# A change to a kernel

A Trainium2 kernel in raw Bass. Each change is traced through the code before it is run; then its result is given, and at the end why.

## The inputs

The reference program's inputs, by name, type and shape:

~~~text
x: float32 [16, 128, 128]
ctx_1024: float32 [16, 128, 128]
g_xattn: float32 [2]
g_ffn: float32 [2]
L0_xattn_w_q: float32 [128, 128]
L0_xattn_b_q: float32 [128]
L0_xattn_w_k: float32 [128, 128]
L0_xattn_b_k: float32 [128]
L0_xattn_w_v: float32 [128, 128]
L0_xattn_b_v: float32 [128]
L0_xattn_w_o: float32 [128, 128]
L0_xattn_b_o: float32 [128]
L0_ffn_gate_w: float32 [128, 64]
L0_ffn_shared_gate_w: float32 [128, 1]
L0_ffn_shared_gate_up_w: float32 [128, 512]
L0_ffn_shared_down_w: float32 [256, 128]
L0_ffn_expert_gate_up_w: float32 [64, 128, 128]
L0_ffn_expert_down_w: float32 [64, 64, 128]
L1_xattn_Wq: float32 [128, 128]
L1_xattn_bq: float32 [128]
L1_xattn_Wk: float32 [128, 128]
L1_xattn_bk: float32 [128]
L1_xattn_Wv: float32 [128, 128]
L1_xattn_bv: float32 [128]
L1_xattn_Wo: float32 [128, 128]
L1_xattn_bo: float32 [128]
L1_ffn_W: float32 [128, 128]
L1_ffn_b: float32 [128]
L1_ffn_V_r: float32 [128, 32]
L1_ffn_C: float32 [128, 32]
~~~

## The kernel

This version passes the check below. Parts that the changes do not touch are left out, as marked.

~~~python
from contextlib import ExitStack
import numpy as np
import concourse.bass as bass
from concourse import mybir
F32 = mybir.dt.float32
F16 = mybir.dt.float16
BF16 = mybir.dt.bfloat16
I32 = mybir.dt.int32
I16 = mybir.dt.int16
ALU = mybir.AluOpType
ACT = mybir.ActivationFunctionType
AXX = mybir.AxisListType.X
P = 128
NB = 16
D = 128
# ... lines 16 to 20 left out
EXPERTS, TOPK, CAP = 64, 8, 64
FE = 64
FS = 256
SLOTS = EXPERTS * CAP
EG = 16
NG = EXPERTS // EG
DIG = 8
# ... lines 28 to 34 stand in the diff
    p = np.arange(P)
    c[:, C_ID:C_ID + P] = np.eye(P)
    c[:, C_TRI:C_TRI + P] = p[:, None] < p[None, :]
# ... lines 38 to 44 stand in the diff
def program(nc, x, ctx, consts, wqkvo, bcol, brow, gates, gate_w, sgu, sdown, egu, edown,
            ffn_wt, ffn_vt, ffn_ct, out):
    with ExitStack() as es:
        def sb(name, shape, dt=F32):
            return es.enter_context(nc.sbuf_tensor(name, shape, dt))
        def sem(name):
            return es.enter_context(nc.semaphore(name))
        bank = [es.enter_context(nc.psum_tensor(f"bank{i}", [P, 512], F32)) for i in range(8)]
        table = nc.dram_tensor("token_table", (T + 1, ROW), F32).ap()
        parts = nc.dram_tensor("expert_parts", (T * TOPK, D), F32).ap()
        X = sb("X", [P, NB, D])
        CON = sb("CON", [P, NCONST])
        W = sb("W", [P, 2, 4, D])
        BC = sb("BC", [P, 2, 3])
        WV = [W[:, layer, 2, :] for layer in range(2)]
        WV_slots = [bass.AP(v.tensor, v.offset + 16, [v.ap[0], [32, J], [-16, 2], [1, 16]]) for v in WV]
        NBO = 3 * D
# ... lines 62 to 72 left out
        DIGS = sb("DIGS", [P, NG, DIG, EG], I16)
        ident = CON[:, C_ID:C_ID + P]
# ... lines 75 to 77 left out
        HL = sb("HL", [P, 2, 2, P], F16)
        SEL = sb("SEL", [P, 2, 2, G, P], F16)
        QS = sb("QS", [P, 2, G, P], F16)
        STORE_A = sb("STORE_A", [P, 2048])
        STORE_B = sb("STORE_B", [P, 2048])
        KS = sb("KS", [P, 2, G, P], F16)
        VM = sb("VM", [P, 2, G, D])
        VM_p = VM[:, :, :, :].rearrange("p b g d -> p b (g d)")
        VM_blocks = [bass.AP(v.tensor, v.offset, [v.ap[0], [32, J], [D + DH, G], [1, DH]]) for v in (VM_p[:, 0, :], VM_p[:, 1, :])]
        NM = sb("NM", [P, G, J], BF16)
# ... lines 88 to 90 left out
        CT_den = bass.AP(CT_v.tensor, CT_v.offset - 16, [CT_v.ap[0], [64, 4], [48, 2], [1, 2]])
# ... lines 92 to 95 left out
        MV = sb("MV", [P, NB, 2])
        MV_now = sb("MV_now", [P, 2])
        RS3 = sb("RS3", [P, NB, 1])
        RS = RS3[:, :, 0]
        VE = sb("VE", [P, NB])
        TB = sb("TB", [P, NB, ROW])
        XNT = sb("XNT", [P, T])
# ... lines 103 to 109 stand in the diff
        LM = sb("LM", [P, NB, EXPERTS])
        MASK = sb("MASK", [P, NB, EXPERTS], BF16)
        POS = ROUTE[:, 1, :, :]
        COUNT = ROUTE[:, 2, :, :]
        SLOT3 = ROUTE[:, 3, :, :].rearrange("p n e -> p (n e)").bitcast(I16).rearrange("p (w n e) -> p w n e", w=2, n=NB)
        SLOT, HI = SLOT3[:, 0, :, :], SLOT3[:, 1, :, :]
        LOW = sb("LOW", [P, NB, EXPERTS], I16)
        TOP = sb("TOP", [P, NB, 8])
        SUMS = sb("SUMS", [P, NB])
# ... lines 119 to 141 stand in the diff
        MV_T = sb("MV_T", [P, 2, 2])
        VAR_T = sb("VAR_T", [P, 2, 1])
        RS_T = sb("RS_T", [P, 2, 1])
        minus_half = sb("minus_half", [P, NB])
        FIRST = sb("FIRST", [1, 1])
        NTOP = sb("NTOP", [P, NB])
        TOPX = sb("TOPX", [P, NB, TOPK])
        ZERO = PART[:, 0, :]
        WF = sb("WF", [P, D])
# ... lines 151 to 157 stand in the diff
        ld_w0, sel_zero, vm_zero, sel_set = sem("ld_w0"), sem("sel_zero"), sem("vm_zero"), sem("sel_set")
        cx_in = [sem("cx_in0"), sem("cx_in1")]
        const_set, dve_set, bias_mm, bias_set = sem("const_set"), sem("dve_set"), sem("bias_mm"), sem("bias_set")
        gates_done = sem("gates_done")
        max_mm, max_got, score_mm, exp_done, pv_mm = (sem(n) for n in ("max_mm", "max_got", "score_mm", "exp_done", "pv_mm"))
        xn_done, tr_mm, xc_done = sem("xn_done"), sem("tr_mm"), sem("xc_done")
        qk_mm, hi_done, split_done = sem("qk_mm"), sem("hi_done"), sem("split_done")
        qs_mm, q_stacked = sem("qs_mm"), sem("q_stacked")
        ks_mm, k_stacked = sem("ks_mm"), sem("k_stacked")
        v_mm, v_done = sem("v_mm"), sem("v_done")
        recip_done, ctx_done, o_mm, x_done, stat_done, mv_done = (
            sem(n) for n in ("recip_done", "ctx_done", "o_mm", "x_done", "stat_done", "mv_done"))
        ctx_turned, ctx_scaled = sem("ctx_turned"), sem("ctx_scaled")
        aggr_done = sem("aggr_done")
        zero_set, zero_st = sem("zero_set"), sem("zero_st")
        e_var, e_rs, e_xn, e_tr, e_xt = (sem(n) for n in ("e_var", "e_rs", "e_xn", "e_tr", "e_xt"))
        m_lg, m_lgc, m_top, m_exp, m_step, m_mask, m_less, m_inv = (
            sem(n) for n in ("m_lg", "m_lgc", "m_top", "m_exp", "m_step", "m_mask", "m_less", "m_inv"))
# ... lines 176 to 184 stand in the diff
        p_first, p_step, p_sum, p_x, p_stat, p_aggr, p_var, p_rs = (
            sem(n) for n in ("p_first", "p_step", "p_sum", "p_x", "p_stat", "p_aggr", "p_var", "p_rs"))
        f_mm, f_x = sem("f_mm"), sem("f_x")
        f_st = sem("f_st")
        x_v = x.rearrange("(n p) d -> p n d", p=P)
# ... lines 190 to 196 stand in the diff
            if isinstance(value, int) and value <= 0:
                return
            eng.wait_ge(semaphore, value)
        def over_batches(eng, layer, step, peeled=2):
# ... lines 201 to 210 left out
        def _(sp):
            sp.dma_start(X[:, 0:4, :], x_v[:, 0:4, :]).then_inc(ld_x[0], 16)
            sp.dma_start(CON[:, :], consts).then_inc(ld_con, 16)
            def ctx_tile(i, p, B, last):
                wait(sp, tr_mm, B - 1)
                b = i * 2 + p
                sp.dma_start(CXB[:, p, :], ctx_v[b, :, :]).then_inc(cx_in[p], 16)
            for p in range(2):
                ctx_tile(0, p, p, False)
            for m in range(1, 4):
                sp.dma_start(X[:, 4 * m:4 * m + 4, :], x_v[:, 4 * m:4 * m + 4, :]).then_inc(ld_x[m], 16)
            sp.dma_start(GW[:, :], gate_w).then_inc(ld_shared, 16)
            sp.dma_start(SGU[:, :], sgu).then_inc(ld_shared, 16)
            sp.dma_start(SD[:, :, :], sdown.rearrange("(c p) d -> p c d", p=P)).then_inc(ld_shared, 16)
            sp.wait_ge(zero_set, 2)
# ... lines 226 to 232 stand in the diff
                later_loads(b)
            with sp.Fori(1, NB // 2) as i:
                for p in range(2):
                    ctx_tile(i, p, i * 2 + p, False)
                    later_loads(i * 2 + p)
            rows_v = table[1:T + 1, :].rearrange("(n p) r -> p n r", p=P)
            sp.wait_ge(e_xn, 5)
            sp.dma_start(rows_v[:, :, 0:D], TB[:, :, 0:D]).then_inc(m_tabw, 16)
            sp.wait_ge(m_w, 1)
            sp.wait_ge(m_dest, 1)
            sp.dma_start(rows_v[:, :, D:ROW], TB[:, :, D:ROW]).then_inc(m_tabw, 16)
            for p in range(2):
                ctx_tile(0, p, NB + p, False)
            sp.wait_ge(y_st, 16 * CH)
            def parts_tile(i, p, n):
                sp.dma_start(PART[:, p, :], parts_v[i * 2 + p, :, :]).then_inc(p_in[p], 16)
            for n in range(4):
                sp.dma_start(PART[:, n, :], parts_v[n, :, :]).then_inc(p_in[n], 16)
            for p in range(2):
                ctx_tile(1, p, NB + 2 + p, False)
            for p in range(2):
                sp.wait_ge(p_first, p + 1)
# ... lines 255 to 257 left out
            with sp.Fori(3, NB // 2) as i:
                for p in range(2):
                    wait(sp, p_step, i * 4 + (2 * p - 7))
                    parts_tile(i, p, i * 2 + p)
                    ctx_tile(i, p, i * 2 + (NB + p), False)
            for m in range(4):
                sp.wait_ge(f_x, m + 1)
                sp.dma_start(out_v[m], OT[:, m, :, :]).then_inc(f_st, 16)
            sp.wait_ge(f_st, 64)
        @block.gpsimd
        def _(pool):
# ... lines 269 to 271 left out
            pool.memset(ones_b[:, :], 1.0).then_inc(const_set, 1)
# ... lines 273 to 278 left out
                row = 16 * (s < 2) + s % 2
                pool.memset(ones[:, :, :, row:row + 1], 1.0).then_inc(vm_zero, 1)
            pool.wait_ge(p_rs, 1)
# ... lines 282 to 288 stand in the diff
            rsqrt_of_variances(2, 4, 8)
            rsqrt_of_variances(3, 8, NB)
            rsqrt_of_variances(4, 0, 12)
# ... lines 292 to 294 left out
            pool.tensor_tensor(TB[:, :, D + EXPERTS:ROW], COUNT[:, :, :],
                               CON[:, C_TOK8:C_TOK8 + NB].rearrange("p (n o) -> p n o", o=1).to_broadcast([P, NB, EXPERTS]),
                               ALU.add).then_inc(m_dest, 1)
            pool.wait_ge(m_exp, 4)
            pool.wait_ge(m_inv, 1)
            pool.tensor_tensor(TB[:, :, D:D + EXPERTS], LM[:, :, :],
                               SUMS[:, :].rearrange("p (n o) -> p n o", o=1).to_broadcast([P, NB, EXPERTS]),
                               ALU.mult).then_inc(m_w, 1)
            pool.wait_ge(zero_st, 16 * (NB + 1))
            pool.wait_ge(m_tabw, 32)
            for g in range(NG):
                pool.wait_ge(m_idx, 1)
# ... lines 307 to 313 stand in the diff
                    c = g * DIG + s
                    pool.wait_ge(g_ys, 2 * g + s // 4 + 1)
                    pool.indirect_dma_start(parts[:, :], bass.IndirectOffsetOnAxis(ap=DST[:, c:c + 1], axis=0),
                                            YS[:, c, :], None, bounds_check=T * TOPK - 1,
                                            oob_is_err=False).then_inc(y_st, 16)
            def tile_sum(p, n, arrived):
                pool.wait_ge(p_in[p], arrived)
                wait(pool, p_sum, n - 2)
                pool.tensor_tensor(HALF[:, :], PART[:, p, 0:512], PART[:, p, 512:1024], ALU.add).then_inc(p_step, 1)
                pool.wait_ge(p_step, n * 2 - 3)
                pool.tensor_tensor(QUARTER[:, :], HALF[:, 0:256], HALF[:, 256:512], ALU.add).then_inc(p_step, 1)
                pool.wait_ge(p_step, n * 2 - 2)
                wait(pool, p_x, n - 1)
                pool.tensor_tensor(YSUM[:, p % 2, :], QUARTER[:, 0:128], QUARTER[:, 128:256], ALU.add).then_inc(p_sum, 1)
# ... lines 328 to 348 left out
        def _(pe):
# ... lines 350 to 363 left out
            def qk_project(layer, p, B):
                wait(pe, xc_done, B + 1)
                for which in range(2):
                    mm = pe.matmul(bank[7][:, which * D:(which + 1) * D], W[:, layer, which, :],
                                   XC[:, p, which * D:(which + 1) * D], start=True, stop=True)
                mm.then_inc(qk_mm, 1)
            def stack(which, done, o):
                for g in range(G):
                    for part in range(2):
                        mm = pe.matmul(bank[o][:, g * P:(g + 1) * P], SEL[:, which, part, g, :], HL[:, which, part, :],
# ... lines 374 to 387 left out
            def first_max_pass(B):
                wait(pe, q_stacked, B + 1)
                wait(pe, k_stacked, B + 1)
                for c in range(J):
                    for g in range(2):
                        mm = max_matmul(0, g, c)
                        if c == J - 1:
                            mm.then_inc(max_mm, 1)
            def max_and_scores(pm, hm, p, h, B):
                wait(pe, max_got, B * 4 + (2 * h + 2))
                wait(pe, exp_done, B * 4 + 2 * h)
                for c in range(J):
                    for u in range(2):
                        mm = max_matmul(pm, 2 * hm + u, c)
# ... lines 402 to 411 left out
            def subtract_max(p, h, B):
                for g in (2 * h, 2 * h + 1):
                    t = bank[2 + g % 2]
                    for c in range(J):
                        mm = pe.matmul(t[:, c * P:(c + 1) * P], NM[:, g, c:c + 1].to_broadcast([P, P]), negid_b[:, :],
                                       start=False, stop=(c == J - 1), skip_group_check=True)
                    mm.then_inc(score_mm, 1)
            def weighted(p, h, B):
# ... lines 420 to 423 left out
                for g in (2 * h, 2 * h + 1):
                    r, slot = g // 2, (g + 2) % G
                    for j in range(J):
                        mm = pe.matmul(bank[6][32 * j:32 * j + 32, r * P:(r + 1) * P], VM[:, p, slot, 32 * j:32 * j + 32],
# ... lines 428 to 434 left out
            def transposed_tiles(layer, m):
                pe.wait_ge(e_xn, 5 * layer + m + 1)
                wait(pe, e_xt, 4 * layer + m)
                for n in range(4):
                    if 4 * m + n == NB - 1:
                        pe.wait_ge(e_xn, 5 * layer + 5)
                    mm = pe.transpose(bank[4][:, n * P:(n + 1) * P], TB[:, 4 * m + n, 0:D], ident)
                mm.then_inc(e_tr, 1)
            def logits(m):
                pe.wait_ge(ld_shared, 48)
                pe.wait_ge(e_xt, m + 1)
                for n in range(4):
                    t = 4 * m + n
                    mm = pe.matmul(bank[m][:, n * 65:(n + 1) * 65], XNT[:, t * P:(t + 1) * P], GW[:, :],
                                   start=True, stop=True)
                mm.then_inc(m_lg, 1)
            def last_products(m):
                pe.wait_ge(e_xt, 4 + m + 1)
                for n in range(4):
# ... lines 454 to 456 left out
                    mm = pe.matmul(bank[m][:, n * P:(n + 1) * P], ones_b[:, :], B3[:, 2 * D:NBO],
# ... lines 458 to 460 left out
            def attention(layer):
# ... lines 462 to 480 left out
                def step(i, p, B, last):
# ... lines 482 to 484 left out
                    for h in range(2):
# ... lines 486 to 512 left out
                        else:
# ... lines 514 to 526 left out
                            if b == 1 and layer == 0:
                                pe.wait_ge(const_set, 4)
# ... lines 529 to 531 left out
                        elif b != 0:
# ... lines 533 to 535 left out
                o_project(layer, 0, B0 + NB - 2)
                next_products[layer](2)
                o_project(layer, 1, B0 + NB - 1)
# ... lines 539 to 545 stand in the diff
                for n in range(4):
                    for c in range(2):
                        mm = pe.matmul(bank[4][:, n * P:(n + 1) * P], HS[:, c, n * P:(n + 1) * P], SD[:, c, :],
                                       start=(c == 0), stop=(c == 1))
                mm.then_inc(h_dn, 1)
# ... lines 551 to 554 left out
            for t in range(7):
                pe.matmul(bank[6][:, (t + 1) * 64:512], ones_b[:, :], MASK[:, t:t + 1, :].to_broadcast([P, 7 - t, 64]),
# ... lines 557 to 560 left out
            for t in range(8):
                pe.matmul(bank[7][:, :], ones_b[:, :], MASK[:, t:t + 1, :].to_broadcast([P, 8, 64]),
                          start=(t == 0), stop=False)
            logits(3)
            def token_numbers(t):
                pe.wait_ge(m_hot, t + 1)
                for g in range(NG):
                    mm = pe.matmul(bank[5][:, g * P:(g + 1) * P], HOT[:, 0, t, g, :, :],
                                   HOT[:, 1, t, g, :, :], start=(t == 0 and g == 0),
                                   stop=(t == NB - 1), skip_group_check=True)
                return mm
# ... lines 572 to 575 left out
            for t in range(8, 15):
                pe.matmul(bank[7][:, (t - 7) * 64:512], ones_b[:, :], MASK[:, t:t + 1, :].to_broadcast([P, 15 - t, 64]),
                          start=False, stop=False)
            pe.matmul(bank[7][:, :], tri_b[:, :], chosen, start=False, stop=False)
            pe.matmul(bank[7][:, :], off_b[:, :], chosen, start=False, stop=True).then_inc(m_pos, 1)
# ... lines 581 to 625 stand in the diff
            shared_up(0, 1)
            pe.wait_ge(h_act, 1)
            shared_up(1, 0)
            shared_down(0)
            pe.wait_ge(h_sh, 1)
# ... lines 631 to 655 stand in the diff
            pe.wait_ge(h_act, 5)
            shared_down(2)
            shared_up(3, 0)
# ... lines 659 to 665 stand in the diff
            last_products(3)
        @block.scalar
        def _(act):
            act.dma_start(W[:, 0, :, :], wqkvo[:, 0, :, :]).then_inc(ld_w0, 16)
            act.dma_start(BC[:, :, :], bcol).then_inc(ld_w0, 16)
            act.wait_ge(const_set, 1)
            act.activation(FIRST[:, :], ones_b[0:1, 0:1], ACT.Tanh)
            act.dma_start(W[:, 1, :, :], wqkvo[:, 1, :, :]).then_inc(ld_w, 16)
            act.dma_start(GT[:, :], gates.rearrange("(a n) -> a n", a=1).to_broadcast([P, 4])).then_inc(ld_b, 16)
            act.dma_start(BR[:, :], brow.rearrange("(a n) -> a n", a=1).to_broadcast([P, NBO])).then_inc(ld_b, 16)
# ... lines 676 to 678 left out
            def transposed(p, B, o=4):
                wait(act, tr_mm, B + 1)
                wait(act, v_mm, B - 1)
                act.activation(XC[:, p, :], bank[o][:, 0:2 * D], ACT.Copy).then_inc(xc_done, 1)
            def values(p, B, o=5):
                wait(act, v_mm, B + 1)
                wait(act, pv_mm, B * 4 - 4)
                act.activation(VM_blocks[p], bank[o][:, 0:D].rearrange("p (j g d) -> p j g d", j=J, g=G),
                               ACT.Copy).then_inc(v_done, 1)
# ... lines 688 to 762 left out
            def logit_exponentials(m):
                act.wait_ge(m_top, m + 1)
                for t in range(4 * m, 4 * m + 4):
                    ins = act.activation(LM[:, t, :], LG[:, t, :], ACT.Exp, bias=NTOP[:, t:t + 1])
                ins.then_inc(m_exp, 1)
# ... lines 768 to 773 left out
            act.activation(SG[:, :], SG[:, :], ACT.Tanh, scale=0.5).then_inc(m_less, 1)
            for t in range(NB):
# ... lines 776 to 780 left out
                act.wait_ge(m_raw, t + 1)
                act.activation(HOT[:, 1, t, :, :, :], HOT[:, 1, t, :, :, :], ACT.Copy,
                               scale=CON[:, C_TOK + t:C_TOK + t + 1]).then_inc(m_hot, 1)
# ... lines 784 to 821 stand in the diff
            shared_tanh(3, 1)
            attention(1)
            transposed_tiles(1, 3)
        @block.vector
        def _(dve):
            def variances(lo, hi):
                dve.tensor_scalar(VE[:, lo:hi], MV[:, lo:hi, 1], EPS, None, ALU.add).then_inc(e_var, 1)
            def normalised(layer, i, p, B):
                wait(dve, tr_mm, B - 1)
                b = i * 2 + p
                if layer == 0:
                    mean, scale = MV[:, b, 0:1], RS3[:, b, :]
                else:
                    dve.wait_ge(p_rs, B + (2 - NB))
                    mean, scale = MV_T[:, p, 0:1], RS_T[:, p, :]
                dve.tensor_scalar(XN[:, p, :], X[:, b, :], mean, scale, ALU.subtract, ALU.mult).then_inc(xn_done, 1)
            def tile_add(i, p, n):
                wait(dve, p_sum, n - 1)
                b = i * 2 + p
                dve.scalar_tensor_tensor(out=X[:, b, :], in0=YSUM[:, p, :], scalar=1.0, in1=X[:, b, :],
                                         op0=ALU.mult, op1=ALU.add).then_inc(p_x, 1)
# ... lines 843 to 851 left out
            def tile_variance_out(p, n):
                dve.wait_ge(p_aggr, n + 1)
                dve.tensor_scalar(VAR_T[:, p, :], MV_T[:, p, 1:2], EPS, None, ALU.add).then_inc(p_var, 1)
# ... lines 855 to 868 left out
            for p in range(2):
                normalised(0, 0, p, p)
            dve.wait_ge(ld_con, 16)
# ... lines 872 to 879 stand in the diff
                for t in range(2):
                    for which, term in ((0, 2 * t + part), (1, 2 * part + t)):
# ... lines 882 to 887 stand in the diff
                dve.tensor_tensor(WF[:, :], bank[6][:, 2 * D:3 * D], FWT[:, :], ALU.add).then_inc(bias_set, 1)
                dve.tensor_tensor(BR[:, 0:2 * D], bank[6][:, 0:2 * D], BR[:, 0:2 * D], ALU.add).then_inc(bias_set, 1)
            def bias_high_part():
                dve.wait_ge(bias_set, 2)
                dve.tensor_copy(BR_part[:, 0, :], BR[:, :]).then_inc(dve_set, 1)
                dve.wait_ge(dve_set, 3)
                dve.tensor_tensor(BR_rest[:, :], BR[:, :], BR_part[:, 0, :], ALU.subtract).then_inc(dve_set, 1)
            def bias_middle_part():
                dve.wait_ge(dve_set, 4)
                dve.tensor_copy(BR_part[:, 1, :], BR_rest[:, :]).then_inc(dve_set, 1)
            def bias_low_part():
                dve.wait_ge(dve_set, 5)
                dve.tensor_tensor(BR[:, :], BR_rest[:, :], BR_part[:, 1, :], ALU.subtract).then_inc(dve_set, 1)
            def bias_rows():
                dve.wait_ge(const_set, 4)
                dve.tensor_copy(B3[0:1, 0:NBO], BR_part[0:1, 0, :])
                dve.tensor_copy(B3[32:33, 0:NBO], BR_part[32:33, 1, :])
                dve.wait_ge(dve_set, 6)
                dve.tensor_copy(B3[64:65, 0:NBO], BR[64:65, :]).then_inc(bias_set, 1)
            def maxima(g, B):
                wait(dve, score_mm, B * 4 + (g - 3))
                wait(dve, max_mm, B * 4 + (g + 1))
                dve.tensor_reduce(NM[:, g, :], bank[g % 2][:, :].rearrange("p (j k) -> p j k", j=J), AXX,
                                  ALU.max).then_inc(max_got, 1)
            def low_parts(layer, B):
                wait(dve, hi_done, B + 1)
                for which in range(2):
                    ins = dve.scalar_tensor_tensor(out=HL[:, which, 1, :], in0=bank[7][:, which * D:(which + 1) * D],
# ... lines 916 to 950 left out
            def link(ins):
                routing_steps[0] += 1
                ins.then_inc(m_step, 1)
                dve.wait_ge(m_step, routing_steps[0])
            def next_tiles(layer, m):
                dve.wait_ge(e_rs, 3 * layer + max(m - 2, 0) + 4)
                for t in range(4 * m, 4 * m + 4) if m < 3 else range(12, NB - 1) if m == 3 else range(NB - 1, NB):
                    ins = dve.tensor_scalar(TB[:, t, 0:D], X[:, t, :], MV[:, t, 0:1], RS[:, t:t + 1],
                                            ALU.subtract, ALU.mult)
                ins.then_inc(e_xn, 1)
            def best(m):
                c = slice(4 * m, 4 * m + 4)
                dve.wait_ge(m_lgc, m + 1)
                for t in range(4 * m, 4 * m + 4):
                    ins = dve.max(TOP[:, t, :], LG[:, t, :])
                link(ins)
                for t in range(4 * m, 4 * m + 4):
                    ins = dve.match_replace(POS[:, t, :], TOP[:, t, :], LG[:, t, :], -3.0e38)
# ... lines 969 to 1134 left out
            def one_hots(t):
                for w, digit in ((0, HI), (1, LOW)):
                    of_tile = digit[:, t, :].rearrange("p (g o e) -> p g o e", g=NG, o=1)
                    ins = dve.tensor_tensor(HOT[:, w, t, :, :, :], of_tile.to_broadcast([P, NG, DIG, EG]),
                                            DIGS[:, :, :, :], ALU.is_equal)
                ins.then_inc(m_raw, 1)
# ... lines 1141 to 1147 left out
            dve.tensor_tensor_scan(COUNT[:, :, :].rearrange(flat), MASK[:, :, :].rearrange(flat),
                                   MASK[:, :, :].rearrange(flat), 0.0, ALU.add, ALU.bypass).then_inc(m_scan, 1)
            dve.wait_ge(m_less, 1)
            dve.tensor_tensor(TOPX[:, :, :], TOP[:, :, :], TOP[:, :, 0:1].to_broadcast([P, NB, TOPK]),
                              ALU.subtract).then_inc(m_less, 1)
            slots(1)
            for t in range(8, NB):
                one_hots(t)
                if t == 9:
                    dve.wait_ge(m_less, 3)
                    link(dve.tensor_reduce(SUMS[:, :], TOPX[:, :, :], AXX, ALU.add))
                    link(dve.reciprocal(SUMS[:, :], SUMS[:, :]))
# ... lines 1160 to 1178 stand in the diff
                dve.tensor_tensor(SH[:, :, :], bank[4][:, :].rearrange("p (n d) -> p n d", n=4),
                                  SG[:, 4 * m:4 * m + 4].rearrange("p (n o) -> p n o", o=1).to_broadcast([P, 4, D]),
                                  ALU.mult).then_inc(h_sh, 1)
                dve.wait_ge(h_sh, m + 1)
# ... lines 1183 to 1229 stand in the diff
            shared_hidden(3, 0)
            shared_hidden(3, 1)
            shared_out(3)
            attention(1)
            last_out(2)
            last_out(3)
def kernel(x, ctx_1024, g_xattn, g_ffn, L0_xattn_w_q, L0_xattn_b_q, L0_xattn_w_k, L0_xattn_b_k, L0_xattn_w_v,
# ... lines 1237 to 1242 left out
    a = np.asarray
# ... lines 1244 to 1274 left out
~~~

## The check

Each version is built for the chip and then run in the instruction-level simulator with its race detector on. The run must end, and the outputs must be finite and agree with the reference within bounds. A version can fail by a data race, a semaphore race, a deadlock, NaN or inf, wrong values, a read of memory that it has not written, or a refusal by the build. The simulator fills memory that was never written with NaN and refuses most reads of bytes that still belong to an earlier tile.

## Change 1, to the kernel above

~~~diff
--- before.py
+++ after.py
@@ -28,7 +28,7 @@
 CH = NG * DIG
 ROW = 256
 EPS = 1e-5
-C_ID, C_TRI, C_QUAD, C_OWN, C_DIG, C_TOK, C_TOK8 = 0, 128, 256, 260, 276, 284, 300
+C_ID, C_TRI, C_QUAD, C_OWN, C_HIGH, C_TOK, C_TOK8 = 0, 128, 256, 260, 276, 284, 300
 NCONST = 316
 def shape_constants():
     c = np.zeros((P, NCONST), np.float32)
@@ -38,7 +38,7 @@
     for j in range(J):
         c[:, C_QUAD + j] = p // 32 == j
     c[:, C_OWN:C_OWN + EG] = p[:, None] % EG == np.arange(EG)[None, :]
-    c[:, C_DIG:C_DIG + DIG] = np.arange(DIG)
+    c[:, C_HIGH:C_HIGH + DIG] = p[:, None] // EG == np.arange(DIG)[None, :]
     c[:, C_TOK:C_TOK + NB] = p[:, None] + P * np.arange(NB)[None, :] + 1
     c[:, C_TOK8:C_TOK8 + NB] = TOPK * (p[:, None] + P * np.arange(NB)[None, :]) - TOPK * np.arange(NB)[None, :] - 1
     return c
@@ -103,7 +103,7 @@
         GW = sb("GW", [P, EXPERTS + 1])
         SGU = sb("SGU", [P, 2 * FS])
         SD = sb("SD", [P, 2, D])
-        EGU = sb("EGU", [P, EXPERTS, 2 * FE])
+        EGU = sb("EGU", [P, 2, EXPERTS, FE])
         ED = sb("ED", [P, EXPERTS // 2, D])
         ROUTE = sb("ROUTE", [P, 4, NB, EXPERTS])
         LG = ROUTE[:, 0, :, :]
@@ -119,23 +119,21 @@
         SG = sb("SG", [P, NB])
         HOT = BIG[:, :].bitcast(F16).rearrange("p (w n g s e) -> p w n g s e", w=2, n=NB, g=NG, s=DIG)
         GA = BIG[:, :].rearrange("p (c r) -> p c r", r=ROW)
-        IDX = sb("IDX", [P, NG, DIG, EG])
-        IDF = sb("IDF", [P, CH])
+        IDX = sb("IDX", [P, NG, DIG, EG], F16)
+        SPREAD = sb("SPREAD", [P, 200], F16)
         IDI = sb("IDI", [P, CH], I32)
-        OWNP = sb("OWNP", [P, DIG, 2, EG])
         WD = sb("WD", [P, CH, 2])
         DST = sb("DST", [P, CH], I32)
-        XG = STORE_A[:, :].rearrange("p (b s n) -> p b s n", b=2, s=DIG)
+        XG = STORE_A[:, :].rearrange("p (b n) -> p b n", b=2)
         TG = sb("TG", [P, 512])
-        H1 = sb("H1", [P, 512])
-        AH = sb("AH", [P, EG // 2, 2, CAP])
-        YT = sb("YT", [P, DIG, DIG, EG // 2, 2])
+        H1 = sb("H1", [P, 2, 512])
+        AH = sb("AH", [P, 2, 4, 2, CAP])
         YS = ROUTE[:, :, :, :].rearrange("p a n e -> p (a n e)").rearrange("p (c d) -> p c d", d=D)
         TS_ = STORE_B[:, 0:1024].rearrange("p (c n) -> p c n", c=2)
         HS = STORE_B[:, 1024:2048].rearrange("p (c n) -> p c n", c=2)
         SH = sb("SH", [P, 4, D])
         PART = YS[:, 0:4 * TOPK, :].rearrange("p (b k) d -> p b (k d)", b=4)
-        HALF = H1[:, :]
+        HALF = H1[:, 0, :]
         QUARTER = TG[:, 0:256]
         YSUM = sb("YSUM", [P, 2, D])
         STATS_T = sb("STATS_T", [P, 2, 6])
@@ -151,7 +149,7 @@
         FWT = sb("FWT", [P, D])
         FVC = sb("FVC", [32, 2, D])
         zrow = sb("zrow", [1, ROW])
-        OT = EGU[:, 0:NB, :].rearrange("p (m n) d -> p m n d", m=4)
+        OT = EGU[:, 0, 0:2 * NB, :].rearrange("p (m n u) f -> p m n (u f)", m=4, u=2)
         ld_con, ld_w, ld_b, ld_moe, ld_ffn = (sem(n) for n in ("ld_con", "ld_w", "ld_b", "ld_moe", "ld_ffn"))
         ld_shared = sem("ld_shared")
         ld_x = [sem(f"ld_x{m}") for m in range(4)]
@@ -176,9 +174,11 @@
         m_scan, m_w, m_dest, m_raw, m_slot = sem("m_scan"), sem("m_w"), sem("m_dest"), sem("m_raw"), sem("m_slot")
         m_pos, m_hot, m_ids, m_idx = sem("m_pos"), sem("m_hot"), sem("m_ids"), sem("m_idx")
         m_tab, m_tabw = sem("m_tab"), sem("m_tabw")
-        g_in = [sem(f"g_in{g}") for g in range(NG)]
-        g_tr, g_xt, g_up, g_tanh, g_h1, g_act, g_dn, g_yt, g_bk, g_ys, g_wd, g_own = (
-            sem(n) for n in ("g_tr", "g_xt", "g_up", "g_tanh", "g_h1", "g_act", "g_dn", "g_yt", "g_bk", "g_ys", "g_wd", "g_own"))
+        spread_zero, spread_set, m_own, m_ids_slots = (
+            sem(n) for n in ("spread_zero", "spread_set", "m_own", "m_ids_slots"))
+        g_in = [sem(f"g_in{q}") for q in range(2 * NG)]
+        g_tr, g_xt, g_gate, g_up, g_tanh, g_h1, g_act, g_dn, g_ys, g_wd = (
+            sem(n) for n in ("g_tr", "g_xt", "g_gate", "g_up", "g_tanh", "g_h1", "g_act", "g_dn", "g_ys", "g_wd"))
         y_st = sem("y_st")
         h_mm, h_tanh, h_h1, h_act, h_dn, h_sh, h_x = (sem(n) for n in ("h_mm", "h_tanh", "h_h1", "h_act", "h_dn", "h_sh", "h_x"))
         p_in = [sem(f"p_in{b}") for b in range(4)]
@@ -190,7 +190,7 @@
         ctx_v = ctx.rearrange("(n p) d -> n p d", p=P)
         out_v = out.rearrange("(m n p) d -> m p n d", p=P, n=4)
         parts_z = parts.rearrange("(b a r) d -> b a (r d)", b=NB, a=P)
-        egu_v = egu.rearrange("(b e) h f -> b h e f", b=NB)
+        egu_v = egu.rearrange("(b e) h (w f) -> b w h e f", b=NB, w=2)
         edown_v = edown.rearrange("(b k u) i h -> b (u i) k h", b=NB, u=2)
         parts_v = parts.rearrange("(n p k) d -> n p (k d)", p=P, k=TOPK)
         def wait(eng, semaphore, value):
@@ -226,7 +226,8 @@
             sp.dma_start(table[0:1, :], zrow[:, :]).then_inc(zero_st, 16)
             def later_loads(b):
                 ne, nk = EXPERTS // NB, EXPERTS // 2 // NB
-                sp.dma_start(EGU[:, bass.ds(b * ne, ne), :], egu_v[b, :, :, :]).then_inc(ld_moe, 16)
+                for w in range(2):
+                    sp.dma_start(EGU[:, w, bass.ds(b * ne, ne), :], egu_v[b, w, :, :, :]).then_inc(ld_moe, 16)
                 sp.dma_start(ED[:, bass.ds(b * nk, nk), :], edown_v[b, :, :, :]).then_inc(ld_moe, 16)
                 sp.dma_start(parts_z[b, :, :], ZERO).then_inc(zero_st, 16)
             for b in range(2):
@@ -282,7 +283,8 @@
             rsqrt_of_variances(1, 0, 4)
             pool.memset(B3[:, :], 0.0).then_inc(const_set, 1)
             pool.memset(zrow[:, :], float(T * TOPK)).then_inc(const_set, 1)
-            pool.memset(AH[:, :, :, :], 0.0).then_inc(const_set, 1)
+            pool.memset(AH[:, :, :, :, :], 0.0).then_inc(const_set, 1)
+            pool.memset(SPREAD[:, :], 0.0).then_inc(spread_zero, 1)
             pool.memset(ZERO, 0.0).then_inc(zero_set, 1)
             pool.wait_ge(const_set, 4)
             pool.memset(zrow[:, 0:D + EXPERTS], 0.0).then_inc(zero_set, 1)
@@ -307,7 +309,7 @@
                 for s in range(DIG):
                     c = g * DIG + s
                     pool.indirect_dma_start(GA[:, c, :], None, table[:, :],
-                                            bass.IndirectOffsetOnAxis(ap=IDI[:, c:c + 1], axis=0)).then_inc(g_in[g], 16)
+                                            bass.IndirectOffsetOnAxis(ap=IDI[:, c:c + 1], axis=0)).then_inc(g_in[c // 4], 16)
             for g in range(NG):
                 pool.wait_ge(g_wd, g + 1)
                 for s in range(DIG):
@@ -539,7 +541,7 @@
             attention(0)
             def shared_up(m, c):
                 for w in range(2):
-                    pe.matmul(bank[4 * c + w][:, :], SGU[:, (2 * w + c) * P:(2 * w + c + 1) * P],
+                    pe.matmul(bank[(0 if m < 2 else 2, 4)[c] + w][:, :], SGU[:, (2 * w + c) * P:(2 * w + c + 1) * P],
                               XNT[:, m * 512:(m + 1) * 512], start=True, stop=True).then_inc(h_mm, 1)
             def shared_down(m):
                 pe.wait_ge(h_act, 2 * m + 2)
@@ -581,45 +583,43 @@
             for t in range(4, NB):
                 mm = token_numbers(t)
             mm.then_inc(m_ids, 1)
-            def expert_in(g):
-                pe.wait_ge(g_in[g], 16 * DIG)
-                for h in range(2):
-                    if g == 1:
-                        pe.wait_ge(g_xt, h + 1)
-                    elif g > 1:
-                        pe.wait_ge(g_ys, 2 * (g - 2) + h + 1)
+            def numbers_by_slot():
+                pe.wait_ge(spread_set, 1)
+                pe.wait_ge(m_slot, 2)
+                pe.wait_ge(m_own, 1)
+                pairs = IDX[:, :, :, :].rearrange("p g s (k u) -> p g s k u", u=2)
+                for u in range(2):
+                    for s in range(DIG):
+                        at = 72 - 64 * u - s
+                        mm = pe.matmul(bank[6][:, 0:CH], SPREAD[:, at:at + P], pairs[:, :, s, :, u],
+                                       start=(u == 0 and s == 0), stop=(u == 1 and s == DIG - 1))
+                mm.then_inc(m_ids_slots, 1)
+            def expert_in(q):
+                h = q % 2
+                pe.wait_ge(g_in[q], 64)
+                wait(pe, g_xt, q - 1)
+                for s in range(4):
+                    mm = pe.transpose(bank[6 + h][:, s * P:(s + 1) * P], GA[:, 4 * q + s, 0:D], ident)
+                mm.then_inc(g_tr, 1)
+            def expert_up(q):
+                h = q % 2
+                pe.wait_ge(g_xt, q + 1)
+                wait(pe, g_act, q - 1)
+                for w in range(2):
                     for s in range(4):
-                        mm = pe.transpose(bank[6 + h][:, s * P:(s + 1) * P], GA[:, g * DIG + 4 * h + s, 0:D], ident)
-                    mm.then_inc(g_tr, 1)
-            def expert_up(g):
-                pe.wait_ge(g_xt, 2 * g + 2)
-                wait(pe, g_act, g)
-                for k in range(EG // 2):
-                    for w in range(2):
-                        for u in range(2):
-                            e = 2 * k + u
-                            mm = pe.matmul(bank[2 + w][64 * u:64 * u + 64, k * CAP:(k + 1) * CAP],
-                                           EGU[:, EG * g + e, w * FE:(w + 1) * FE],
-                                           XG[:, g % 2, :, :].rearrange("p s (a e) -> p s a e", e=EG)[:, :, :, e],
-                                           start=True, stop=True)
-                mm.then_inc(g_up, 1)
-            def expert_down(g):
-                pe.wait_ge(g_act, g + 1)
-                wait(pe, g_yt, g)
-                for k in range(EG // 2):
-                    mm = pe.matmul(bank[k // 4][:, k % 4 * P:(k % 4 + 1) * P], ED[:, g * (EG // 2) + k, :],
-                                   AH[:, k, :, :], start=True, stop=True)
+                        k = 4 * q + s
+                        mm = pe.matmul(bank[2 + 2 * w + h][:, s * P:(s + 1) * P], EGU[:, w, 2 * k:2 * k + 2, :].rearrange("p u f -> p (u f)"),
+                                       XG[:, h, s * P:(s + 1) * P], start=True, stop=True)
+                    mm.then_inc((g_gate, g_up)[w], 1)
+            def expert_down(q):
+                h = q % 2
+                pe.wait_ge(g_act, q + 1)
+                wait(pe, g_ys, q - 1)
+                for s in range(4):
+                    mm = pe.matmul(bank[h][:, s * P:(s + 1) * P], AH[:, h, s, :, :], ED[:, 4 * q + s, :],
+                                   start=True, stop=True)
                 mm.then_inc(g_dn, 1)
-            def expert_back(g):
-                pe.wait_ge(g_yt, g + 1)
-                pe.wait_ge(g_xt, (4, 6, 8, 8)[g])
-                for h in range(2):
-                    if g == 3:
-                        pe.wait_ge(g_ys, 4 + h + 1)
-                    for s in range(4):
-                        mm = pe.transpose(bank[6 + h][:, s * P:(s + 1) * P],
-                                          YT[:, 4 * h + s, :, :, :].rearrange("p a k u -> p (a k u)"), ident)
-                    mm.then_inc(g_bk, 1)
+            numbers_by_slot()
             pe.wait_ge(m_lgc, 4)
             shared_up(0, 0)
             pe.wait_ge(m_idx, 1)
@@ -631,25 +631,19 @@
             shared_up(1, 1)
             shared_down(1)
             pe.wait_ge(m_slot, 2)
-            pe.wait_ge(ld_moe, 32 * NB)
+            pe.wait_ge(ld_moe, 48 * NB)
             expert_in(0)
-            expert_up(0)
             expert_in(1)
-            pe.wait_ge(h_act, 3)
-            expert_down(0)
-            expert_up(1)
-            expert_back(0)
-            expert_in(2)
-            expert_down(1)
-            expert_up(2)
-            expert_back(1)
-            expert_in(3)
-            expert_down(2)
-            expert_up(3)
-            expert_back(2)
-            expert_down(3)
-            expert_back(3)
-            pe.wait_ge(g_yt, NG)
+            pe.wait_ge(h_act, 4)
+            pe.wait_ge(h_sh, 2)
+            for q in range(2 * NG):
+                expert_up(q)
+                if q > 0:
+                    expert_down(q - 1)
+                if q + 2 < 2 * NG:
+                    expert_in(q + 2)
+            expert_down(2 * NG - 1)
+            pe.wait_ge(g_act, 2 * NG)
             shared_up(2, 0)
             pe.wait_ge(h_sh, 2)
             shared_up(2, 1)
@@ -659,7 +653,6 @@
             pe.wait_ge(h_sh, 3)
             shared_up(3, 1)
             shared_down(3)
-            pe.wait_ge(g_xt, 2 * NG)
             pe.wait_ge(g_ys, 2 * NG)
             attention(1)
             transposed_tiles(1, 3)
@@ -784,38 +777,24 @@
             def shared_tanh(m, c):
                 act.wait_ge(h_mm, 4 * m + 2 * c + 1)
                 wait(act, h_h1, 2 * (m - 1) + c + 1)
-                act.activation(TS_[:, c, :], bank[4 * c][:, :], ACT.Tanh, scale=0.5).then_inc(h_tanh, 1)
-            def expert_in(g):
-                for h in range(2):
-                    act.wait_ge(g_tr, 2 * g + h + 1)
-                    wait(act, g_up, g - 1)
-                    act.activation(XG[:, g % 2, 4 * h:4 * h + 4, :],
-                                   bank[6 + h][:, :].rearrange("p (s n) -> p s n", s=4), ACT.Copy).then_inc(g_xt, 1)
-            def expert_tanh(g):
-                act.wait_ge(g_up, g + 1)
-                wait(act, g_h1, g)
-                act.activation(TG[:, :], bank[2][:, :], ACT.Tanh, scale=0.5).then_inc(g_tanh, 1)
-            def expert_out(g):
-                act.wait_ge(g_dn, g + 1)
-                wait(act, g_bk, 2 * g)
-                for b in range(2):
-                    ins = act.activation(YT[:, :, :, :, :].rearrange("p s a k u -> p (s a) k u")[:, :, 4 * b:4 * b + 4, :],
-                                         bank[b][:, :].rearrange("p (k u n) -> p n k u", k=4, u=2), ACT.Copy)
-                ins.then_inc(g_yt, 1)
+                act.activation(TS_[:, c, :], bank[(0 if m < 2 else 2, 4)[c]][:, :], ACT.Tanh, scale=0.5).then_inc(h_tanh, 1)
+            def expert_in(q):
+                h = q % 2
+                act.wait_ge(g_tr, q + 1)
+                wait(act, g_up, q - 1)
+                act.activation(XG[:, h, 0:512], bank[6 + h][:, :], ACT.Copy).then_inc(g_xt, 1)
+            def expert_tanh(q):
+                act.wait_ge(g_gate, q + 1)
+                wait(act, g_h1, q)
+                act.activation(TG[:, :], bank[2 + q % 2][:, :], ACT.Tanh, scale=0.5).then_inc(g_tanh, 1)
             for m, c in ((0, 0), (0, 1), (1, 0), (1, 1)):
                 shared_tanh(m, c)
             expert_in(0)
-            expert_tanh(0)
             expert_in(1)
-            expert_out(0)
-            expert_tanh(1)
-            expert_in(2)
-            expert_out(1)
-            expert_tanh(2)
-            expert_in(3)
-            expert_out(2)
-            expert_tanh(3)
-            expert_out(3)
+            for q in range(2 * NG):
+                expert_tanh(q)
+                if q + 2 < 2 * NG:
+                    expert_in(q + 2)
             shared_tanh(2, 0)
             shared_tanh(2, 1)
             shared_tanh(3, 0)
@@ -872,8 +851,9 @@
             dve.tensor_scalar(negid_b[:, :], ident, -1.0, None, ALU.mult).then_inc(dve_set, 1)
             dve.tensor_copy(tri_b[:, :], CON[:, C_TRI:C_TRI + P])
             dve.tensor_scalar(off_b[:, :], ident, -float(CAP), None, ALU.mult)
-            dve.tensor_copy(DIGS[:, :, :, :], CON[:, C_DIG:C_DIG + DIG].rearrange("p (g s o) -> p g s o", g=1, o=1)
-                            .to_broadcast([P, NG, DIG, EG])).then_inc(dve_set, 1)
+            for s in range(DIG):
+                ins = dve.memset(DIGS[:, :, s, :], s)
+            ins.then_inc(dve_set, 1)
             dve.wait_ge(sel_zero, 1)
             rows = ident.rearrange("p (g j d) -> p g j d", j=J, g=G)
             for part in range(2):
@@ -882,6 +862,9 @@
                         out_rows = SEL[:, which, part, :, :].rearrange("p g (j t d) -> p g j t d", j=J, t=4)
                         ins = dve.tensor_copy(out_rows[:, :, :, term, :], rows)
             ins.then_inc(sel_set, 1)
+            dve.wait_ge(spread_zero, 1)
+            high = SPREAD[:, 72:72 + DIG * DIG].rearrange("p (h l) -> p h l", l=DIG)[:, :, 0]
+            dve.tensor_copy(high, CON[:, C_HIGH:C_HIGH + DIG]).then_inc(spread_set, 1)
             def output_biases():
                 dve.wait_ge(bias_mm, 1)
                 dve.wait_ge(ld_b, 32)
@@ -1160,19 +1143,20 @@
                     dve.tensor_scalar(SUMS[:, :], SUMS[:, :], TH[:, 2:3], 0.5, ALU.mult, ALU.mult).then_inc(m_inv, 1)
             dve.wait_ge(m_ids, 1)
             own = CON[:, C_OWN:C_OWN + EG]
-            link(dve.tensor_tensor(IDX[:, :, :, :], bank[5][:, :].rearrange("p (g s e) -> p g s e", g=NG, s=DIG),
-                                   own.rearrange("p (o u e) -> p o u e", o=1, u=1).to_broadcast([P, NG, DIG, EG]), ALU.mult))
-            link(dve.tensor_reduce(IDF[:, :].rearrange("p (g s) -> p g s", g=NG), IDX[:, :, :, :], AXX, ALU.add))
-            dve.tensor_copy(IDI[:, :], IDF[:, :]).then_inc(m_idx, 1)
+            dve.tensor_tensor(IDX[:, :, :, :], bank[5][:, :].rearrange("p (g s e) -> p g s e", g=NG, s=DIG),
+                              own.rearrange("p (o u e) -> p o u e", o=1, u=1).to_broadcast([P, NG, DIG, EG]),
+                              ALU.mult).then_inc(m_own, 1)
+            dve.wait_ge(m_ids_slots, 1)
+            dve.tensor_copy(IDI[:, :], bank[6][:, 0:CH]).then_inc(m_idx, 1)
             link(dve.tensor_scalar(SG[:, :], SG[:, :], 0.25, 0.25, ALU.mult, ALU.add))
             def shared_hidden(m, c):
                 dve.wait_ge(h_tanh, 2 * m + c + 1)
                 dve.wait_ge(h_mm, 4 * m + 2 * c + 2)
                 wait(dve, h_dn, m)
-                dve.scalar_tensor_tensor(out=HS[:, c, :], in0=TS_[:, c, :], scalar=1.0, in1=bank[4 * c][:, :],
+                dve.scalar_tensor_tensor(out=HS[:, c, :], in0=TS_[:, c, :], scalar=1.0, in1=bank[(0 if m < 2 else 2, 4)[c]][:, :],
                                          op0=ALU.add, op1=ALU.mult).then_inc(h_h1, 1)
                 dve.wait_ge(h_h1, 2 * m + c + 1)
-                dve.tensor_tensor(HS[:, c, :], HS[:, c, :], bank[4 * c + 1][:, :], ALU.mult).then_inc(h_act, 1)
+                dve.tensor_tensor(HS[:, c, :], HS[:, c, :], bank[(0 if m < 2 else 2, 4)[c] + 1][:, :], ALU.mult).then_inc(h_act, 1)
             def shared_out(m):
                 dve.wait_ge(h_dn, m + 1)
                 wait(dve, h_x, m)
@@ -1183,47 +1167,45 @@
                 dve.scalar_tensor_tensor(out=X[:, 4 * m:4 * m + 4, :], in0=SH[:, :, :], scalar=TH[:, 2:3],
                                          in1=X[:, 4 * m:4 * m + 4, :], op0=ALU.mult, op1=ALU.add).then_inc(h_x, 1)
             def slot_data(g):
-                dve.wait_ge(g_in[g], 16 * DIG)
-                mine = GA[:, g * DIG:(g + 1) * DIG, D:ROW].rearrange("p s (w e) -> p s w e", w=2)[:, :, :, EG * g:EG * g + EG]
-                link(dve.tensor_tensor(OWNP[:, :, :, :], mine,
-                                       own.rearrange("p (o u e) -> p o u e", o=1, u=1).to_broadcast([P, DIG, 2, EG]), ALU.mult))
-                link(dve.tensor_reduce(WD[:, g * DIG:(g + 1) * DIG, :], OWNP[:, :, :, :], AXX, ALU.add))
+                for q in (2 * g, 2 * g + 1):
+                    dve.wait_ge(g_in[q], 64)
+                for u in range(2):
+                    rows = GA[64 * u:64 * u + 64, g * DIG:(g + 1) * DIG, D:ROW]
+                    mine = bass.AP(rows.tensor, rows.offset + 1 * (EG * g + u), [rows.ap[0], [ROW + 2, DIG], [EXPERTS, 2]])
+                    ins = dve.tensor_copy(WD[64 * u:64 * u + 64, g * DIG:(g + 1) * DIG, :], mine)
+                link(ins)
                 dve.tensor_copy(DST[:, g * DIG:(g + 1) * DIG], WD[:, g * DIG:(g + 1) * DIG, 1]).then_inc(g_wd, 1)
-            def expert_hidden(g):
-                dve.wait_ge(g_tanh, g + 1)
-                dve.scalar_tensor_tensor(out=H1[:, :], in0=TG[:, :], scalar=1.0, in1=bank[2][:, :],
+            def expert_hidden(q):
+                h = q % 2
+                dve.wait_ge(g_tanh, q + 1)
+                wait(dve, g_act, q - 1)
+                dve.scalar_tensor_tensor(out=H1[:, h, :], in0=TG[:, :], scalar=1.0, in1=bank[2 + h][:, :],
                                          op0=ALU.add, op1=ALU.mult).then_inc(g_h1, 1)
-                dve.wait_ge(g_h1, g + 1)
-                wait(dve, g_dn, g)
+                dve.wait_ge(g_h1, q + 1)
+                dve.wait_ge(g_up, q + 1)
+                wait(dve, g_dn, q - 1)
                 for u in range(2):
-                    r = slice(64 * u, 64 * u + 64)
-                    ins = dve.tensor_tensor(AH[r, :, u, :], H1[r, :].rearrange("p (k n) -> p k n", k=EG // 2),
-                                            bank[3][r, :].rearrange("p (k n) -> p k n", k=EG // 2), ALU.mult)
+                    r, c = slice(64 * u, 64 * u + 64), slice(64 * u, 64 * u + CAP)
+                    ins = dve.tensor_tensor(AH[r, h, :, u, :], H1[r, h, :].rearrange("p (k n) -> p k n", k=4)[:, :, c],
+                                            bank[4 + h][r, :].rearrange("p (k n) -> p k n", k=4)[:, :, c], ALU.mult)
                 ins.then_inc(g_act, 1)
-            def weighted_outputs(g):
-                for h in range(2):
-                    dve.wait_ge(g_bk, 2 * g + h + 1)
-                    c = g * DIG + 4 * h
-                    dve.tensor_tensor(YS[:, c:c + 4, :], bank[6 + h][:, :].rearrange("p (s d) -> p s d", s=4),
-                                      WD[:, c:c + 4, 0:1].to_broadcast([P, 4, D]), ALU.mult).then_inc(g_ys, 1)
+            def weighted_outputs(q):
+                dve.wait_ge(g_dn, q + 1)
+                dve.tensor_tensor(YS[:, 4 * q:4 * q + 4, :], bank[q % 2][:, :].rearrange("p (s d) -> p s d", s=4),
+                                  WD[:, 4 * q:4 * q + 4, 0:1].to_broadcast([P, 4, D]), ALU.mult).then_inc(g_ys, 1)
             shared_hidden(0, 0)
             shared_hidden(0, 1)
             shared_hidden(1, 0)
             shared_out(0)
             shared_hidden(1, 1)
             shared_out(1)
-            slot_data(0)
-            expert_hidden(0)
-            slot_data(1)
-            expert_hidden(1)
-            weighted_outputs(0)
-            slot_data(2)
-            expert_hidden(2)
-            weighted_outputs(1)
-            slot_data(3)
-            expert_hidden(3)
-            weighted_outputs(2)
-            weighted_outputs(3)
+            for q in range(2 * NG):
+                if q % 2 == 0:
+                    slot_data(q // 2)
+                expert_hidden(q)
+                if q > 0:
+                    weighted_outputs(q - 1)
+            weighted_outputs(2 * NG - 1)
             shared_hidden(2, 0)
             shared_hidden(2, 1)
             shared_out(2)
~~~

### Trace

1. The hunks in order.
 - Constants: C_DIG becomes C_HIGH, 8 columns at 276, holding `p // 16 == h`.
 - Buffers: EGU is [P,2,64,64]; IDX is F16; SPREAD is new; IDF, OWNP and YT go; XG, H1, AH and OT are reshaped.
 - Semaphores: g_in grows to 8; spread_zero, spread_set, m_own, m_ids_slots and g_gate are added; g_yt, g_bk and g_own go.
 - SP: three ld_moe loads per b. Pool: SPREAD memset, gathers counted on g_in[c // 4].
 - PE: numbers_by_slot in bank 6, expert stages per q = 0..7, shared_up banks (0 or 2, 4).
 - ACT: copy and tanh per q. DVE: DIGS memsets, SPREAD fill, IDX/IDI, slot_data, expert_hidden, weighted_outputs.

2. Does the spreading matmul put numbers in the right partitions? bank[5] has partition (hi, e') and column (g, low, e); `own` keeps e' == e. SPREAD is nonzero at column 72 + 8h for rows with p // 16 == h. With `at = 72 - 64 * u - s`, the output row is 64u + 8h + s. For u=0, s=0, at=72 and the slice ends at 200, the exact width. For u=1, s=7, at=1 and h=7 gives row 127. A middle case, u=1, s=3, h=2, gives 83 = 64 + 19. Column (g, k) selects expert 16g + 2k + u. The mapping is right. Only the first matmul has start=True; it covers all 128 partitions and columns 0:32, so the 15 later ones accumulate.

3. Does F16 lose a token number? The numbers run 1..2048, and fp16 holds integers exactly to 2048. HOT already carried them as F16. Each output sums one nonzero term in fp32. Exact.

4. Who writes SPREAD first? Pool memsets it and increments spread_zero; DVE waits for it, writes `high` (8 columns, step 8, inside 72:136) and increments spread_set; PE waits on that. Could DVE's wait close a cycle with `rsqrt_of_variances(1, 0, 4)`, which stands before the memset? DVE's layer-0 `normalised` calls precede the new wait and read RS3 for tiles 0 and 1, so that rsqrt's input must be produced earlier on DVE. The lines with its waits are left out, but no later DVE value is needed for tiles 0..3. After it Pool runs only memsets up to SPREAD. No cycle shows. const_set still reaches 4 with B3, zrow and AH in place.

5. Bank 6 before numbers_by_slot: the position sums were there. `pe.wait_ge(m_slot, 2)` comes after the slot work on DVE, `m_own` covers IDX, and DVE reads bank 6 only after m_ids_slots. Bank 5 is overwritten by shared_up(0,1) only after `pe.wait_ge(m_idx, 1)`, later than the IDX multiply. Bank 6 is next written by expert_in(0), after g_in[0], whose gathers wait m_idx. HOT and GA share BIG; m_idx follows m_ids, so HOT is consumed. The cycle test: DVE's m_ids_slots wait needs m_slot and m_own, both incremented earlier on DVE. Closed.

6. DIGS: eight memsets write every s plane of an I16 tile, values 0..7, and the last increments dve_set, keeping its count at 2. An integer constant in an int16 memset is ordinary; the Trainium skill does not list a restriction.

7. EGU loads: `egu_v[b, w]` is [128, 4, 64], and so is `EGU[:, w, ds(b*4, 4), :]`. The total is 3·16·16 = 768 = 48·NB. OT covers 32·64 = 2048 elements from EGU's start, the same bytes as the former 16·128.

8. slot_data: for partition half u and tile c = 8g + k the expert is 16g + 2k + u. The access pattern starts at D + 16g + u, steps ROW + 2 = 258 per k and 64 between weight and destination. For k=7, g=3, u=1 the column is 128 + 48 + 1 + 14 = 191, and 255 for the destination, the last of the row. Correct. Is `link` on only the u=1 copy enough for the later DST read of both halves? The Trainium skill calls VectorE strict FIFO and says a semaphore or one intervening op removes the stale read; the linked u=1 op finishes behind u=0. Both g_in values are waited at the full 64.

9. Expert products. expert_up writes (u f) × (u' n); expert_hidden takes the diagonal blocks, columns `slice(64 * u, 64 * u + CAP)`. AH off-diagonal blocks stay at the Pool memset's zero, since DVE writes only AH[64u.., h, :, u, :]. Memset to DVE order: `dve.wait_ge(const_set, 4)` in bias_rows. expert_down contracts (u f) with ED[:, 4q+s], whose rows are (u i), giving slot rows (u n), which match WD and DST. Shapes [64,4,64] agree, and the two-input op has one SBUF and one PSUM tensor.

10. Banks and reuse by q.
 - q=0: up in 2 and 4, down in 0, transposes in 6. q=1: 3, 5, 1, 7. q=2 reuses q=0's.
 - expert_up(2) waits g_act 1: tanh(0) and both DVE reads of banks 2 and 4 are over.
 - expert_down(2) waits g_ys 1: bank 0 is read. expert_in(2) waits g_xt 1: bank 6 is copied.
 - ACT's expert_in(2) overwrites XG[:,0] after g_up 1. TG is rewritten by tanh(1) after g_h1 1. AH[:,0] for q=2 is written after g_dn 1; H1[:,0] after g_act 1.
 - Bank 2 is free of logits by m_lgc 4; banks 0, 1, 4, 5 of shared work by h_act 4 and h_sh 2.
 - Last trip q=7: expert_up waits g_act 6, expert_down(7) waits g_act 8 and g_ys 6.

11. Can the loop lock? PE in trip q runs up(q), down(q-1), in(q+2). down(q-1) needs hidden(q-1), which needs tanh(q-1), g_up q and g_dn q-2, all earlier. ACT runs in 0, in 1, tanh 0, in 2, tanh 1; in(q+2) needs PE's in(q+2), after down(q-1), which needs only tanh(q-1). DVE's weighted(q-1) follows hidden(q), and down(q+1) needs only g_ys q. slot_data(g) waits for gathers, which Pool issues with no DVE wait after m_idx. Scatter tile c waits `2 * g + s // 4 + 1`, exactly weighted(c // 4). No cycle.

12. The tail. shared_up(2,0) goes to banks 2 and 3 after g_act 8. shared_up(2,1) uses 4 and 5, free by the same wait. shared_down(2) writes bank 4 after h_act 6. shared_up(3,0) reuses 2 and 3 after h_act 5. shared_down(3) waits h_act 8, so attention(1) finds 2 and 3 read. Removed `g_xt` 8 is implied by g_act 8; g_ys 8 frees banks 0 and 1. HALF and QUARTER reuse H1 and TG after all y_st scatters, which follow g_ys. ACT and DVE use the same bank expression as PE.

13. Space shrinks: H1 +2048 and SPREAD +400 bytes against YT -4096, IDX -1024, OWNP -1024, IDF -128. Five more semaphores net in g_in and names, plus one or two, is slight, though the total is not printed.

14. No fault was found. The riskiest new access is the bank 6 number spread followed by the single-step WD copy; `pe.wait_ge(m_slot, 2)` with m_own closes the first and the 258-step sum the second. Remaining doubt lies in left-out lines. The forecast is a pass.

Verdict before the run: it passes the check (chance of passing: 84 in 100).

### Result

The version passed the check. It also gave the right result on a Trainium2 chip.

## Why change 1 passed

A near version failed with a data race:

~~~text
RaceCondition: Single-core race (core 0)
WRITE(H1) without proper synchronization with prior op READ(H1) which is DVE instruction #426, but this WRITE is only synchronized with DVE instructions through #425.
Prior Instruction I-4350 : DVE TensorTensor wait:S[g_up]>=1 out=[dt.float32@AH_set:[[1024, 64], [128, 4], [1, 64]]] in=[dt.float32@H1_set:[[512, 64], [128, 4], [1, 64]], dt.float32@bank4_set:[[512, 64], [128, 4], [1, 64]]] op=AluOpType.mult 
[cut]
~~~

From that version to this one:

~~~diff
--- before.py
+++ after.py
@@ -127,5 +127,5 @@
         XG = STORE_A[:, :].rearrange("p (b n) -> p b n", b=2)
         TG = sb("TG", [P, 512])
-        H1 = sb("H1", [P, 512])
+        H1 = sb("H1", [P, 2, 512])
         AH = sb("AH", [P, 2, 4, 2, CAP])
         YS = ROUTE[:, :, :, :].rearrange("p a n e -> p (a n e)").rearrange("p (c d) -> p c d", d=D)
@@ -134,5 +134,5 @@
         SH = sb("SH", [P, 4, D])
         PART = YS[:, 0:4 * TOPK, :].rearrange("p (b k) d -> p b (k d)", b=4)
-        HALF = H1[:, :]
+        HALF = H1[:, 0, :]
         QUARTER = TG[:, 0:256]
         YSUM = sb("YSUM", [P, 2, D])
@@ -1179,5 +1179,6 @@
                 h = q % 2
                 dve.wait_ge(g_tanh, q + 1)
-                dve.scalar_tensor_tensor(out=H1[:, :], in0=TG[:, :], scalar=1.0, in1=bank[2 + h][:, :],
+                wait(dve, g_act, q - 1)
+                dve.scalar_tensor_tensor(out=H1[:, h, :], in0=TG[:, :], scalar=1.0, in1=bank[2 + h][:, :],
                                          op0=ALU.add, op1=ALU.mult).then_inc(g_h1, 1)
                 dve.wait_ge(g_h1, q + 1)
@@ -1186,5 +1187,5 @@
                 for u in range(2):
                     r, c = slice(64 * u, 64 * u + 64), slice(64 * u, 64 * u + CAP)
-                    ins = dve.tensor_tensor(AH[r, h, :, u, :], H1[r, :].rearrange("p (k n) -> p k n", k=4)[:, :, c],
+                    ins = dve.tensor_tensor(AH[r, h, :, u, :], H1[r, h, :].rearrange("p (k n) -> p k n", k=4)[:, :, c],
                                             bank[4 + h][r, :].rearrange("p (k n) -> p k n", k=4)[:, :, c], ALU.mult)
                 ins.then_inc(g_act, 1)
~~~

The easiest place to break was the reuse of H1 by `expert_hidden`. Before the change, `expert_up(g)` did `wait(pe, g_act, g)`, so g_up, then g_tanh, told DVE that the previous H1 reads had finished. The change relaxes this to `wait(pe, g_act, q - 1)`: g_tanh at q + 1 now proves only that `expert_hidden(q - 2)` is done.

The near version kept one `H1` of 512 columns. Its message names a WRITE(H1) against a READ(H1) by DVE instruction #426, with the writer synchronized only through #425. The prior instruction, I-4350, waits g_up>=1, so it belongs to q = 0. The writer's line is cut; by the code the next write of H1 after that read is the one `scalar_tensor_tensor` of q = 1, where g_act 1 was awaited by nothing it had seen.

In the passing version `H1[:, h, :]` makes the reuse distance two, and `wait(dve, g_act, q - 1)` states that order on DVE. By the code the chain through `expert_up` already implies that wait, so the second half of H1 is the essential part; either edit alone is not run. The deciding rule comes from the message: on DVE, same-engine program order does not count as synchronization for an overwrite. The skill pages show same-engine read-after-write as unsafe, but do not measure this write-after-read.

The trace in hindsight. Step 10 decided it: "H1[:,0] after g_act 1" is the order that the near version lacked for its single H1, although step 14 ranked the bank 6 spread as riskier. Step 13 is false in "Five more semaphores net in g_in and names": g_in adds 4, five names are new and three go, so the net is 6. The other numbers recomputed agree, among them 768, 83, 127, 191 and 255.

Step 4 rested partly on left-out rsqrt waits, and step 6 on a guess about integer memsets. The pass settles both doubts for the simulator and the build, and the right result on the chip supports them there.

To carry over. When a pipeline wait is loosened from the previous trip to the one before it, recheck every single-copy buffer that the old wait protected indirectly, including one written and read by the same engine. Either its number of copies must match the new distance, or a wait or an explicit drain must cover the previous trip's reads, as the wait on g_h1 does for TG.
